# A change to a kernel

A Trainium2 kernel in raw Bass. Each change is traced through the code before it is run; then its result is given, and at the end why.

## The inputs

The reference program's inputs, by name, type and shape:

~~~text
x: float32 [4, 256, 256]
ctx_2048: float32 [4, 64, 256]
L0_attn_w_qkv: float32 [256, 768]
L0_attn_b_qkv: float32 [768]
L0_attn_w_o: float32 [256, 256]
L0_xattn_ln_w: float32 [256]
L0_xattn_ln_b: float32 [256]
L0_xattn_wq: float32 [2048, 256]
L0_xattn_wq_scale: float32 []
L0_xattn_q_in_scale: float32 [256]
L0_xattn_wqx: float32 [2048, 256]
L0_xattn_wqx_scale: float32 []
L0_xattn_qx_in_scale: float32 [256]
L0_xattn_wk: float32 [1024, 256]
L0_xattn_wk_scale: float32 []
L0_xattn_k_in_scale: float32 [256]
L0_xattn_wv: float32 [1024, 256]
L0_xattn_wv_scale: float32 []
L0_xattn_v_in_scale: float32 [256]
L0_xattn_w_kv_x: float32 [2048, 256]
L0_xattn_qln_w: float32 [128]
L0_xattn_qln_b: float32 [128]
L0_xattn_kln_w: float32 [128]
L0_xattn_kln_b: float32 [128]
L0_xattn_qxln_w: float32 [128]
L0_xattn_qxln_b: float32 [128]
L0_xattn_kxln_w: float32 [128]
L0_xattn_kxln_b: float32 [128]
L0_xattn_wproj: float32 [256, 4096]
L0_xattn_proj_w_scale: float32 []
L0_xattn_proj_in_scale: float32 []
L0_xattn_proj_smooth: float32 [4096]
L0_ffn_w_gate: float32 [256, 64]
L0_ffn_w_shared_up: float32 [256, 128]
L0_ffn_w_shared_down: float32 [64, 256]
L0_ffn_w_up: float32 [64, 256, 64]
L0_ffn_w_down: float32 [64, 32, 256]
L1_attn_Wq: float32 [256, 2048]
L1_attn_bq: float32 [2048]
L1_attn_Wcmp: float32 [256, 1]
L1_attn_bcmp: float32 [1]
L1_attn_Wk: float32 [256, 128]
L1_attn_bk: float32 [128]
L1_attn_Wv: float32 [256, 128]
L1_attn_bv: float32 [128]
L1_attn_Wlk: float32 [256, 2048]
L1_attn_blk: float32 [2048]
L1_attn_Wlv: float32 [256, 2048]
L1_attn_blv: float32 [2048]
L1_attn_qn_w: float32 [128]
L1_attn_kn_w: float32 [128]
L1_attn_Wo: float32 [2048, 256]
L1_attn_bo: float32 [256]
L1_xattn_context_lens: int32 [1]
L1_xattn_Wq: float32 [256, 256]
L1_xattn_bq: float32 [256]
L1_xattn_gq: float32 [256]
L1_xattn_Wk: float32 [256, 256]
L1_xattn_bk: float32 [256]
L1_xattn_gk: float32 [256]
L1_xattn_Wv: float32 [256, 256]
L1_xattn_bv: float32 [256]
L1_xattn_Wk_img: float32 [256, 256]
L1_xattn_bk_img: float32 [256]
L1_xattn_gk_img: float32 [256]
L1_xattn_Wv_img: float32 [256, 256]
L1_xattn_bv_img: float32 [256]
L1_xattn_Wo: float32 [256, 256]
L1_xattn_bo: float32 [256]
L1_ffn_W_router: float32 [8, 256]
L1_ffn_W_sgate: float32 [1, 256]
L1_ffn_Ws_gate_up: float32 [256, 1408]
L1_ffn_Ws_down: float32 [704, 256]
L1_ffn_We_gate_up: float32 [8, 256, 352]
L1_ffn_We_down: float32 [8, 176, 256]
~~~

## The kernel

This version passes the check below. Parts that the changes do not touch are left out, as marked.

~~~python
from contextlib import ExitStack
import concourse.bass as bass
from concourse import mybir
F32 = mybir.dt.float32
BF16 = mybir.dt.bfloat16
U16 = mybir.dt.uint16
U32 = mybir.dt.uint32
F32R = mybir.dt.float32r
ALU = mybir.AluOpType
ACT = mybir.ActivationFunctionType
AX_X = mybir.AxisListType.X
P = 128
B = 4
S = 256
H = 256
NT = S // P
HC = H // P
SC = 64
# ... lines 19 to 21 left out
N_WORK = 16100
N_CONSTS = 1988
N_BIG = 24576
N_SIDE = 8448
AT_D = 6656
BLOCK, NBLOCK, RING = 2048, 20, 3
# ... lines 28 to 30 left out
AT_SIDE = AT_BIG + N_BIG
AT_REST = AT_SIDE + N_SIDE
AT_RING = AT_SIDE + 4360
AT_ROOM = AT_RING + RING * BLOCK
N_ALL = 57048
HIGH = 0xFFFFF000
class Carve:
    def __init__(self, arena, at=0, end=None):
        self.arena, self.at, self.end = arena, at, end or arena.shape[1]
    def f32(self, *shape):
        n = 1
        for d in shape:
            n *= d
        ap = self.arena[:, self.at:self.at + n]
        self.at += n
        assert self.at <= self.end, (self.at, self.end)
        if len(shape) == 1:
            return ap
        names = "abcd"[:len(shape)]
        return ap.rearrange(f"p ({' '.join(names)}) -> p {' '.join(names)}", **dict(zip(names, shape)))
# ... lines 51 to 65 left out
def norm_out(nc, g, after, ps_y, x, r, st, mv, tiles, var_ready, scale=None):
# ... lines 67 to 69 left out
        after(nc.vector.scalar_tensor_tensor(out=r, in0=ps_y, scalar=scale, in1=x, op0=ALU.mult, op1=ALU.add))
# ... lines 71 to 73 left out
        last = nc.vector.bn_stats(st[:, t, :], r[:, t, :])
    after(last)
    for t in range(tiles):
        last = nc.vector.bn_aggr(mv[:, t, :], st[:, t, :])
    after(last)
    nc.vector.tensor_tensor(mv[:, :, 1], mv[:, :, 1], g.eps[:, 0:tiles], ALU.add).then_inc(var_ready, 1)
def norm_end(nc, g, r, mv, rstd, dst, tiles):
# ... lines 81 to 85 left out
    return nc.gpsimd.tensor_tensor(dst, r, each(rstd), ALU.mult)
class Stage:
    def __init__(self, tensor, scalar, vector, gpsimd):
        self.tensor, self.scalar, self.vector, self.gpsimd = tensor, scalar, vector, gpsimd
# ... lines 90 to 95 stand in the diff
    xt_ps, xt_ready, qk_ps, q_ready, k_ready, v_ps, v_ready, bq_ready = g.sems(
        "a_xt_ps a_xt a_qk_ps a_q a_k a_v_ps a_v a_bq")
    sc_ps, mx_ready, p_ready, pt_ps, pt_ready, o_ps, cx_ready, cw_ps, cn_ready, ct_ps, ct_ready = g.sems(
        "a_sc a_mx a_p a_pt_ps a_pt a_o a_cx a_cw a_cn a_ct_ps a_ct")
    y_ps, y_taken, var_ready, room_free = g.sems("a_y a_y_taken a_var a_room")
    high_ready, high_sent, low_ready, *sent = g.sems("a_high a_high_copied a_low a_sent0 a_sent1 a_sent2")
    xT = w.f32(HC, S)
    qT = w.f32(4, S)
# ... lines 104 to 107 left out
    pT = w.f32(2, 384)
    cx = w.f32(4, S)
    rs = w.f32(2, NT, NH // 2)
# ... lines 111 to 115 left out
    bq = w.f32(4)
# ... lines 117 to 132 left out
    def by_head(rows, chunks=2):
# ... lines 134 to 148 left out
            def turn(b):
                pe.wait_ge(g.x_loaded if b == 0 else g.x_rest, 16)
                if b:
                    pe.wait_ge(v_ready, NT * (2 * b))
                x = rows_of(g, b, NT)
                for c in range(HC):
                    for t in range(NT):
                        last = nc.tensor.transpose(ps[:, 5, c * S + t * P:c * S + (t + 1) * P],
                                                   x[:, t, c * P:(c + 1) * P], ident)
                last.then_inc(xt_ps, 1)
# ... lines 159 to 249 left out
            def project(b):
                pe.wait_ge(ct_ready, b + 1)
                if b + 2 < B:
                    pe.wait_ge(xt_ready, b + 3)
                elif b + 2 == B:
                    pe.wait_ge(v_ready, NT * 2 * B)
                else:
                    pe.wait_ge(y_taken, b)
                for t in range(NT):
                    for k in range(HC):
                        last = nc.tensor.matmul(ps[:, 5, t * H:(t + 1) * H], ctxT[:, k, t * P:(t + 1) * P], wo[:, k, :],
                                                start=k == 0, stop=k == HC - 1)
                last.then_inc(y_ps, 1)
# ... lines 263 to 368 left out
            def after(_):
                nc.vector.drain()
# ... lines 371 to 485 left out
FC = 17
FROWS = [P] * 16 + [64]
FN = sum(FROWS)
HB = 2
HT = 4
HS = HT * P
def ffn(nc, g, pre, layer, rows_ready=None):
    ps = g.ps
# ... lines 494 to 501 left out
    NW = COPIES * GAP
# ... lines 503 to 508 left out
    g_ps, u_ps, s_ps, sg_ready, gu_ready, h_ready, y_ps, var_ready, room_free, lg_less, sel_ready = g.sems(
        " ".join(pre + n for n in "g u s sg gu h y var room lg_less sel".split()))
    r = w_r.f32(HT, H)
    xT = w_x.f32(HC, HS)
# ... lines 513 to 516 left out
    wt = w_wt.f32(HT, NW)
    tmp = w_tmp.f32(HT, NR)
    st, mv, rstd = w_tmp.f32(HT, 6), w_tmp.f32(HT, 2), w_tmp.f32(HT)
    rest = w_rest.f32(HS)
# ... lines 521 to 533 left out
    def tensor(pe):
# ... lines 535 to 582 left out
        def spread(b, c):
            m = FROWS[c]
            out, cols = ps[0:m, 4 + c % 2, :], slice(c * P, c * P + m)
# ... lines 586 to 591 left out
            if c >= 2:
                pe.wait_ge(h_ready, b * FC + c - 1)
# ... lines 594 to 598 left out
        def down(b, t):
            piece, first, bank = [(i, at, bank) for i, (half, at, tiles, bank) in enumerate(pieces)
                                  if half == b and at <= t < at + tiles][0]
            for c in range(FC):
                m = FROWS[c]
                if t == 0:
                    pe.wait_ge(h_ready, b * FC + c + 1)
# ... lines 606 to 611 stand in the diff
        yield
        pe.wait_ge(in_loaded, 32)
        logits(0)
        yield
        for b in range(HB):
# ... lines 617 to 635 left out
            if FC - 1 < SPREAD:
                spread(b, FC - 1)
# ... lines 638 to 653 stand in the diff
            for c in range(HC):
                last = nc.scalar.activation(xT[:, c, :], ps[:, banks(0)[0] + c, :], ACT.Copy)
# ... lines 656 to 687 left out
    def vector(dve):
        def after(_):
            nc.vector.drain()
# ... lines 691 to 802 left out
        for b in range(HB):
# ... lines 804 to 821 left out
            if b + 1 < HB:
                tokens_in(b + 1)
                output(0)
                if layer:
                    less_max(b + 1)
                choose(b + 1)
# ... lines 828 to 842 stand in the diff
            sp.wait_ge(room_free, n + 2)
# ... lines 844 to 850 stand in the diff
def prep_xattn0(nc, g, part):
    names = (("q",), ("qx",), ("k", "kx"), ("v",))[part]
    for n in names:
# ... lines 854 to 861 left out
        if n != "v":
            for k in range(HC):
                cols = w[:, k, 0:heads * P].rearrange("p (h d) -> p h d", d=P)
# ... lines 865 to 879 left out
def xattn0(nc, g):
    NH, G, HG = 16, 8, 4
    ps, w, w2, w3 = g.ps, Carve(g.work, 0, N_WORK - 4 - 3072), Carve(g.big, 8 * BLOCK), Carve(g.room)
    wkx = g.b_w["kx"][0]
    ident = g.ident
    SOURCES = "q qx k v".split()
# ... lines 886 to 890 left out
    pj_ps, ring_out, sq_ready, ms_ready, rr_ready, qn_ready, tq_ps = g.sems(
        "b_pj b_ring_out b_sq b_ms b_rr b_qn b_tq")
# ... lines 893 to 900 left out
    qT = w.f32(2, HG, S)
    qn = w.f32(2, HG * P)
    sq = w.f32(2, HG * P)
    pr = w.f32(2, 512)
    pT = w.f32(2, 512)
    ybf = w.bf16(2, 512)
    mbf = w.bf16(2, 512)
    sp = w.f32(2, 512)
    yin = w.bf16(2, HC * S)
    nmx = w.f32(2, 8)
    rs = w.f32(2, 8)
# ... lines 912 to 917 left out
    kT = w2.f32(G, S)
# ... lines 919 to 926 left out
    NTASK = len(tasks)
    NSLOT = B * NTASK
    pair_end = [n for n, (kind, h) in enumerate(tasks) if kind == "x" or h % 2]
    NPAIR = len(pair_end)
# ... lines 931 to 958 left out
    normed = [n for n, u in enumerate(units) if u[1] in ("q", "qx", "k", "kx")]
# ... lines 960 to 1027 left out
        def turn(n):
            pe.wait_ge(qn_ready, norm_of[n] + 1)
            for i in range(HG):
                last = nc.tensor.transpose(ps[:, BANK[n % 3], i * P:(i + 1) * P],
                                           qn[:, norm_of[n] % 2, i * P:(i + 1) * P], ident)
            last.then_inc(tq_ps, 1)
# ... lines 1034 to 1134 left out
        def squares(n):
            i = norm_of[n]
            act.wait_ge(pj_ps, n + 1)
            if i >= 2:
                act.wait_ge(ms_ready, i - 1)
            nc.scalar.activation(sq[:, i % 2, :], ps[:, BANK[n % 3], :], ACT.Square).then_inc(sq_ready, 1)
# ... lines 1141 to 1244 left out
        def after(_):
            nc.vector.drain()
# ... lines 1247 to 1253 left out
        def unit_normed(n):
            i = norm_of[n]
            dve.wait_ge(rr_ready, i + 1)
            if i >= 2:
                dve.wait_ge(tq_ps, i - 1)
            nc.vector.tensor_tensor(qn[:, i % 2, :].rearrange("p (h d) -> p h d", h=HG),
                                    ps[:, BANK[n % 3], :].rearrange("p (h d) -> p h d", h=HG),
                                    rr[:, i % 2, :].unsqueeze(2).to_broadcast([P, HG, P]),
                                    ALU.mult).then_inc(qn_ready, 1)
# ... lines 1263 to 1405 left out
    used = {"proj": (cq_used, (B - 1) * NPAIR + of_head + 1), "ring": (pj_ps, len(units)), "all": (cq_used, B * NPAIR)}
    return Stage(tensor, scalar, vector, gpsimd), sync, used, rows_normed
def fp8_step(nc, after, y, m):
# ... lines 1409 to 1417 stand in the diff
    folded, y_taken, wl_ps, wl_ready, we_ready, ent_ready, c_ps, c_in, csq, cms, crr, cn, cr, cv_ready = g.sems(
        " ".join("d_" + n for n in "folded y_taken wl_ps wl we ent c_ps c_in csq cms crr cn cr cv".split()))
    pj_ps, pj_out, sq_ready, ms_ready, rr_ready, qn_ready, qr_ready, wl_in, cv_in, ring_ps, ring_out = g.sems(
        " ".join("d_" + n for n in "pj pj_out sq ms rr qn qr wl_in cv_in ring_ps ring_out".split()))
    sc_ps, sm_ready, p_ready, pn_ready, xs_ready, xe_ready, xm_ready, xr_ready, xn_ready, o_ps, cx_ready, cx_used = g.sems(
# ... lines 1423 to 1447 stand in the diff
    st, mv, rstd = w.f32(NT, 6), w.f32(NT, 2), w.f32(NT)
    KINDS = ("q", "q", "k", "k", "v", "v")
    NU = 4 * len(KINDS)
# ... lines 1451 to 1453 left out
    NTASK = 3 * NH // 2
    NPAIR = NH // 2
# ... lines 1456 to 1459 left out
    before = [(0, "t", 0), (0, "u", 0), (0, "u", 1), (0, "c", 0), (0, "u", 2), (0, "u", 3)]
# ... lines 1461 to 1488 left out
    LAST_TURNED = max(u for u in range(NU) if unit_of(u)[0] != "v")
    place = {e: i for i, e in enumerate(before + [e for slot in range(NSLOT) for e in ring(slot)])}
    BANK = (2, 5)
    PJ_BANK = (4, 7)
# ... lines 1493 to 1501 left out
    def rotate_unit(eng, u):
# ... lines 1503 to 1509 stand in the diff
            n = b * NU + u
            if n >= 2:
                pe.wait_ge(pj_out, n - 1)
            if b and u == 0:
# ... lines 1514 to 1520 stand in the diff
            b, kind, j = e
# ... lines 1522 to 1537 left out
            if n >= 2:
                pe.wait_ge(ring_out, n - 1)
            for a, tile in enumerate(src):
                last = nc.tensor.transpose(ps[:, BANK[n % 2], a * P:(a + 1) * P], tile, ident)
# ... lines 1542 to 1548 stand in the diff
            pe.wait_ge(ent_ready, b + 1)
            for i, wt in enumerate((wck, wcv)):
                for c in range(HC):
# ... lines 1552 to 1579 stand in the diff
                pe.wait_ge(ring_out, place[b, "c", 0] + 1)
# ... lines 1581 to 1587 left out
            nc.tensor.matmul(bank[:, NC + P:512], q[:, P:S], kk, start=False, stop=True).then_inc(sc_ps, 1)
        def values(b, m):
            pe.wait_ge(ring_out, place[b, "x", m] + 1)
# ... lines 1591 to 1594 left out
            if m % 2 == 0:
                pe.wait_ge(pj_out, b * NU + 6 * (m // 2) + 6)
            for i in range(2):
                h = 2 * m + i
# ... lines 1599 to 1606 stand in the diff
            pe.wait_ge(cx_ready, b * NPAIR + m + 1)
# ... lines 1608 to 1617 left out
        for slot in range(NSLOT):
# ... lines 1619 to 1640 left out
            if b is not None and b + 1 < B and n == E_SLOT:
                pe.wait_ge(pj_out, b * NU + n + FIRST_UNITS)
                entries(b + 1)
            if slot == LAST - 3:
                pe.wait_ge(pj_out, B * NU)
                next(ahead)
            elif slot in (LAST - 2, LAST - 1):
                next(ahead)
            elif slot == LAST + 2:
                pe.wait_ge(p_ready, B * NH)
# ... lines 1651 to 1657 stand in the diff
            if b * 16 + i >= 2:
                act.wait_ge(ms_ready, b * 16 + i - 1)
            nc.scalar.activation(sq[:, i % 2, :], qs[:, u % 3, :], ACT.Square).then_inc(sq_ready, 1)
        def turned(e):
            b, kind, j = e
            n = place[e]
# ... lines 1664 to 1670 stand in the diff
                ins = nc.scalar.activation(kT[:, 0, :, 0:NC], bank[:, 0:NC].unsqueeze(1).to_broadcast([P, HG, NC]),
                                           ACT.Copy, scale=gain[:, 1:2])
            elif kind == "u":
                what, t, k, _, _ = unit_of(j)
# ... lines 1675 to 1681 stand in the diff
                if b * NH + j >= 4:
                    act.wait_ge(o_ps, b * NPAIR + j // 2 - 1)
                ins = nc.scalar.activation(pT[:, j % 4, :], bank[:, 0:384], ACT.Copy)
            else:
                if b * NPAIR + j >= 2:
                    act.wait_ge(o_ps, b * NPAIR + j - 1)
                ins = nc.scalar.activation(pTs[:, j % 2, :], bank[:, 0:256], ACT.Copy)
            ins.then_inc(ring_out, 1)
        def entries_again(b):
            if b:
                act.wait_ge(sc_ps, b * NH)
            act.wait_ge(ring_out, place[b, "c", 0] + 1)
            nc.scalar.activation(kT[:, 1, :, 0:NC], kT[:, 0, :, 0:NC], ACT.Copy).then_inc(ck_ready, 1)
        def entry_exps(s):
            act.wait_ge(wl_ready, s + 1)
            nc.scalar.activation(wl, wl, ACT.Exp).then_inc(we_ready, 1)
        def entry_squares(s):
            act.wait_ge(c_in, s + 1)
            nc.scalar.activation(csqr, cks, ACT.Square, accum_out=css).then_inc(csq, 1)
        def heads(b, h):
# ... lines 1702 to 1709 left out
            nc.scalar.activation(pr[:, h % 2, 0:P], ps[:, h % 2, NC:NC + P], ACT.Exp,
                                 bias=nmx[:, h % 2, 0:1], accum_out=rs[:, h % 2, 0:1])
            nc.scalar.activation(pr[:, h % 2, P:384], ps[:, h % 2, 2 * NC + P:512], ACT.Exp,
                                 bias=nmx[:, h % 2, 1:2], accum_out=rs[:, h % 2, 1:2])
# ... lines 1714 to 1730 stand in the diff
            if bm is not None:
# ... lines 1732 to 1738 left out
            first = [e for e in ring(slot) if slot % 3 == 2 and e[1] in "tuc"]
# ... lines 1740 to 1751 left out
            if bm is not None:
# ... lines 1753 to 1755 left out
                nc.scalar.activation(cx[:, m % 2].rearrange("p i s -> p (i s)"), ps[:, 3, :],
# ... lines 1757 to 1772 stand in the diff
            dve.wait_ge(pj_ps, n + 1)
# ... lines 1774 to 1780 stand in the diff
            if prev:
                dve.wait_ge(ring_ps, place[prev[-1] // NU, "u", prev[-1] % NU] + 1)
            nc.vector.tensor_tensor(qs[:, u % 3, :], ps[:, PJ_BANK[u % 2], :],
                                    (bq if kind == "q" else blk)[:, k % 4 * 512:(k % 4 + 1) * 512],
                                    ALU.add).then_inc(pj_out, 1)
        def norm_in(b, u):
            i = unit_of(u)[3]
            dve.wait_ge(sq_ready, b * 16 + i + 1)
            after(nc.vector.tensor_reduce(ss[:, i % 2, :], sq[:, i % 2, :].rearrange("p (h d) -> p h d", h=HG),
                                          AX_X, ALU.add))
            nc.vector.tensor_scalar(ss[:, i % 2, :], ss[:, i % 2, :], 1.0 / P, EPS_RMS,
                                    ALU.mult, ALU.add).then_inc(ms_ready, 1)
        def unit_normed(b, u):
            i = unit_of(u)[3]
            dve.wait_ge(rr_ready, b * 16 + i + 1)
            rows = qs[:, u % 3, :].rearrange("p (h d) -> p h d", h=HG)
            nc.vector.tensor_tensor(rows, rows, rr[:, i % 2, :].unsqueeze(2).to_broadcast([P, HG, P]),
                                    ALU.mult).then_inc(qn_ready, 1)
        w4 = wl.rearrange("p (c i) -> p c i", i=RATIO)
        def entry_logits(s):
            dve.wait_ge(wl_ps, s + 1)
            if s >= 2:
                dve.wait_ge(room_free, s - 1)
            nc.vector.tensor_scalar(wl, ps[:, PJ_BANK[1], 0:S], bcmp, None, ALU.add).then_inc(wl_in, 1)
            nc.vector.drain()
        def entry_less_max():
            after(nc.vector.tensor_reduce(lmax, w4, AX_X, ALU.max))
            nc.vector.tensor_tensor(w4, w4, lmax.unsqueeze(2).to_broadcast([P, NC, RATIO]),
                                    ALU.subtract).then_inc(wl_ready, 1)
        def entry_shares(s):
            dve.wait_ge(we_ready, s + 1)
            after(nc.vector.tensor_reduce(lmax, w4, AX_X, ALU.add))
# ... lines 1813 to 1819 stand in the diff
                nc.vector.tensor_copy(ent[:, :, NC:P], ent[:, :, 0:NC]).then_inc(ent_ready, 1)
        def entries_in(s):
            dve.wait_ge(c_ps, s + 1)
            nc.vector.tensor_tensor(cks, ps[:, PJ_BANK[1], 0:P], bck, ALU.add).then_inc(c_in, 1)
            nc.vector.tensor_tensor(cvn, ps[:, PJ_BANK[1], P:2 * P], bcv, ALU.add).then_inc(cv_in, 1)
        def entries_meansq(s):
            dve.wait_ge(csq, s + 1)
            nc.vector.tensor_scalar(css, css, 1.0 / P, EPS_RMS, ALU.mult, ALU.add).then_inc(cms, 1)
        def entries_normed(s):
            dve.wait_ge(crr, s + 1)
            nc.vector.tensor_scalar(cks, cks, crs, None, ALU.mult).then_inc(cn, 1)
# ... lines 1831 to 1869 left out
        def add_x(b):
            dve.wait_ge(cx_used, b * NPAIR + NPAIR)
            dve.wait_ge(xbo_ready, b + 1)
            nc.vector.tensor_tensor(r, ps[:, 6, :].rearrange("p (t n) -> p t n", t=NT), r,
# ... lines 1874 to 1900 stand in the diff
            if coming and n == E_SLOT + 1:
                entries_in(b + 1)
# ... lines 1903 to 1932 left out
            if slot - LAST in (-2, -1, 0, 1, 2, 3):
                next(ahead)
# ... lines 1935 to 1941 stand in the diff
            nc.gpsimd.tensor_tensor(rr[:, i % 2, :], ss[:, i % 2, :], g.minus_half[:, 0:HG],
                                    ALU.pow).then_inc(rr_ready, 1)
        def rotated_at(b, u):
            kind, t, k, i, _ = unit_of(u)
            pool.wait_ge(qn_ready, b * 16 + i + 1)
            rotate_unit(nc.gpsimd, u).then_inc(qr_ready, 1)
        def entries_root(s):
            pool.wait_ge(cms, s + 1)
            nc.gpsimd.tensor_tensor(crs, css, g.minus_half[:, 0:1], ALU.pow).then_inc(crr, 1)
# ... lines 1951 to 1965 stand in the diff
            for what in (spx, rep):
                rows = what[:, m % 2, :].rearrange("p (a c) -> p a c", c=NC)
# ... lines 1968 to 1973 left out
        def sparse_out(b, m):
            pool.wait_ge(xr_ready, b * NPAIR + m + 1)
            rows = spx[:, m % 2, :].rearrange("p (a c) -> p a c", c=NC)
            nc.gpsimd.tensor_tensor(rows, rows, srs[:, m % 2, :].unsqueeze(2).to_broadcast([P, 4, NC]),
                                    ALU.mult).then_inc(xn_ready, 1)
        def add_bias(b):
            if b + 1 < B:
# ... lines 1981 to 1986 stand in the diff
            pool.wait_ge(var_ready, b + 1)
            norm_end(nc, g, r, mv, rstd, rows_of(g, b, NT), NT).then_inc(room_free, 1)
# ... lines 1989 to 2017 left out
    used = [(pj_out, B * NU), (ring_out, place[B - 1, "u", LAST_TURNED] + 1), (xbo_ready, B)]
# ... lines 2019 to 2025 stand in the diff
        "e_xt_ps e_xt e_q_ps e_q_in e_ss e_ms e_rq e_qp e_qt_ps e_qt")
    k_ps, v_ps, v_in, k_in, kss, kms, krq, kp_ready, kt_ps, kt_ready, kp_cleared, cleared, v_cleared = g.sems(
        "e_k_ps e_v_ps e_v_in e_k_in e_kss e_kms e_krq e_kp e_kt_ps e_kt e_kp_cleared e_cleared e_v_cleared")
# ... lines 2029 to 2052 stand in the diff
    def bank2(i):
        return ps[:, i:i + 2, :].rearrange("p a n -> p (a n)")
# ... lines 2055 to 2201 left out
        def squares(rows, room, sums, done):
            for t in range(NT):
                last = nc.scalar.activation(room[:, t, :], rows[:, t, :], ACT.Square, accum_out=sums[:, t:t + 1])
            last.then_inc(done, 1)
# ... lines 2206 to 2262 left out
        def after(_):
            nc.vector.drain()
# ... lines 2265 to 2411 left out
        self.nc, self.ctx, self.of_part = nc, ctx, None
    def sems(self, names):
        if self.of_part is not None:
            new = [self.nc.alloc_semaphore(name=n) for n in names.split()]
            self.of_part += new
            return new
        return [self.ctx.enter_context(self.nc.semaphore(n)) for n in names.split()]
def build(nc, d, out):
    with ExitStack() as ctx:
# ... lines 2421 to 2423 left out
        g.ps = ctx.enter_context(nc.psum_tensor("ps", [P, 8, 512], F32))
        def at(name, cols, first, dt=F32):
            return nc.alloc_sbuf_tensor_at(name, [P, cols], dt, offset=base + 4 * first)
# ... lines 2427 to 2430 left out
        g.work = g.x_and_work[:, B * NT * H:]
        g.big = at("big", N_BIG, AT_BIG)
        g.side = at("side", N_SIDE, AT_SIDE)
        consts = at("consts", N_CONSTS, 0)
        g.sel_r = at("sel_r", FN, AT_REST, F32R)
        g.halves = at("halves", HS, AT_REST + FN, F32R)
# ... lines 2437 to 2442 stand in the diff
        cc = Carve(consts)
        g.ident = cc.f32(P)
        g.minus_half, g.eps = cc.f32(8), cc.f32(8)
        g.high_bits = g.room[:, N_ALL - AT_ROOM - 1:].bitcast(U32)
# ... lines 2447 to 2469 left out
        for layer in range(2):
# ... lines 2471 to 2480 left out
        def load_xattn0(sp):
            s = g.b_loaded
            sp.dma_start(g.b_w["q"][0], rearr(d["b_wq"], HC)).then_inc(g.b_w_loaded[0], 16)
            for j, n in enumerate("q qx k v".split()):
                sp.dma_start(g.b_ins[:, j, :], d["b_ins_" + n]).then_inc(s, 16)
                sp.dma_start(g.b_ws[:, j:j + 1], d["b_ws_" + n].partition_broadcast(P)).then_inc(s, 16)
# ... lines 2487 to 2491 left out
            for j, n in enumerate(("in", "w")):
                sp.dma_start(g.b_out_scale[:, j:j + 1], d["b_ps_" + n].partition_broadcast(P)).then_inc(s, 16)
            for n, loaded in zip("qx k kx v".split(), (1, 2, 2, 3)):
# ... lines 2495 to 2521 stand in the diff
            for n, dst in zip("bq bk bv bo gq gk".split(), g.e_weights[6:]):
                sp.dma_start(dst, d["e_" + n].partition_broadcast(P)).then_inc(g.e_loaded, 16)
        def load_gates(sp, layer):
            sp.dma_start(g.ffn_weights[layer][1], rearr(d[f"f{layer}_wg"], HC)).then_inc(g.ffn_loaded[layer][0], 16)
        def load_up(sp, layer):
            sp.dma_start(g.ffn_weights[layer][2], rearr(d[f"f{layer}_wu"], HC)).then_inc(g.ffn_loaded[layer][1], 16)
        def load_experts(sp, layer):
            wr, _, _, wd, sel = g.ffn_weights[layer]
            n, (s_in, _, s_sel, s_down) = f"f{layer}_", g.ffn_loaded[layer]
            sp.dma_start(wr, rearr(d[n + "wr"], HC)).then_inc(s_in, 16)
            sp.dma_start(sel[0:(128, 96)[layer], :].bitcast(U16), d[n + "sel"]).then_inc(s_sel, 16)
# ... lines 2533 to 2535 left out
        with nc.Block() as block:
            @block.sync
            def _(sp):
# ... lines 2539 to 2550 left out
            def _(pool):
# ... lines 2552 to 2555 left out
        def part(run):
            g.of_part = []
            run()
            with nc.Block() as block:
                @block.gpsimd
                def _(pool):
                    nc.clear_and_free_semaphores(g.of_part)
            g.of_part = None
# ... lines 2564 to 2570 stand in the diff
                    load_blocks(sp, load_in_xattn0)
                    sp.wait_ge(*used["proj"])
                    load_experts(sp, 0)
                    sp.wait_ge(*used["ring"])
# ... lines 2575 to 2606 stand in the diff
                    load_xattn1(sp)
                    for signal, count in used[0:2]:
                        sp.wait_ge(signal, count)
                    e_clear(sp, d_in["zeros"])
                    sp.wait_ge(*used[2])
# ... lines 2612 to 2616 left out
                def _(pe):
# ... lines 2618 to 2623 left out
                def _(act):
# ... lines 2625 to 2630 left out
                def _(dve):
# ... lines 2632 to 2634 left out
                    rest(cross)
                    rest(experts)
                @block.gpsimd
                def _(pool):
# ... lines 2639 to 2645 stand in the diff
    import numpy as np
# ... lines 2647 to 2735 left out
~~~

## The check

Each version is built for the chip and then run in the instruction-level simulator with its race detector on. The run must end, and the outputs must be finite and agree with the reference within bounds. A version can fail by a data race, a semaphore race, a deadlock, NaN or inf, wrong values, a read of memory that it has not written, or a refusal by the build. The simulator fills memory that was never written with NaN and refuses most reads of bytes that still belong to an earlier tile. The race detector takes semaphore waits and drains, with what follows from them, as order. Queue order serves between TensorE's matmuls and transposes, except in the row-tile case below; on another engine it does not order a compute instruction's write after an earlier compute instruction's read, whatever the distance. It also counts as data races, when nothing orders them, two engines on one PSUM bank and 32-partition quadrant, reads included; two matmuls from different row tiles of one tiling mode into one bank and quadrant; and two Pool instructions in which different Q7 cores both read or both write the same 16 partitions, the cores being counted from each operand's start partition. A wait on an engine's compute instruction covers its earlier compute instructions. Most reads of SBUF or PSUM bytes last written under another tensor's name are refused, padding included.

## Change 1, to the kernel above

~~~diff
--- before.py
+++ after.py
@@ -90,6 +90,11 @@
 def rest(steps):
     for _ in steps:
         pass
+def beside(steps, others):
+    for step in steps:
+        if step == "beside":
+            next(others, None)
+    rest(others)
 def attn0(nc, g, load):
     NH, HD, STRIP = 16, 16, 32
     ps, w = g.ps, Carve(g.work)
@@ -606,6 +611,10 @@
                 last = nc.tensor.matmul(ps[:, bank, (t - first) * H:(t - first + 1) * H],
                                         hT[c][0:m, t * P:(t + 1) * P], wd[0:m, c, :],
                                         start=c == 0, stop=c == FC - 1)
+                if b and c and c % 4 == 0:
+                    if layer == 0 and t == 0 and c == 4:
+                        pe.wait_ge(h_ready, HB * FC)
+                    yield "beside"
             if t + 1 == first + pieces[piece][2]:
                 last.then_inc(y_ps, 1)
         turn_tokens(0)
@@ -638,16 +647,16 @@
             ahead = b + 1 < HB
             if b == 0:
                 pe.wait_ge(down_loaded, 32)
-            down(b, 0)
+            yield from down(b, 0)
             if ahead:
                 turn_tokens(b + 1)
-            down(b, 1)
+            yield from down(b, 1)
             if ahead:
                 logits(b + 1)
-            down(b, 2)
+            yield from down(b, 2)
             if ahead and layer == 0:
                 positions(b + 1)
-            down(b, 3)
+            yield from down(b, 3)
     def scalar(act):
         def tokens_in():
             act.wait_ge(xt_ps, 1)
@@ -828,15 +837,18 @@
                 within_capacity(b + 1)
                 output(1)
         for n in (2, 3, 4):
+            yield "beside"
             output(n)
     def gpsimd(pool):
         nc.gpsimd.sem_inc(room_free, 1)
         for n, (b, tile, tiles, _) in enumerate(pieces):
+            if b and tile == 0:
+                yield "beside"
             part = slice(tile, tile + tiles)
             pool.wait_ge(var_ready, n + 1)
             norm_end(nc, g, r[:, part], mv[:, part], rstd[:, part], rows(b, tile, tiles), tiles).then_inc(room_free, 1)
-    def gates_used(sp):
-        sp.wait_ge(h_ready, HB * FC)
+    def gates_used(sp, chunks):
+        sp.wait_ge(h_ready, FC + chunks)
     def store(sp):
         rows_to = g.out.rearrange("b (t p) n -> p (b t) n", p=P)
         for n, (b, tile, tiles, _) in enumerate(pieces):
@@ -844,7 +856,7 @@
             at = b * HT + tile
             sp.dma_start(rows_to[:, at:at + tiles], rows(b, tile, tiles)).then_inc(g.out_sent, 16)
         sp.wait_ge(g.out_sent, 16 * len(pieces))
-    return Stage(tensor, scalar, vector, gpsimd), gates_used, store
+    return Stage(tensor, scalar, vector, gpsimd), gates_used, store, (room_free, 2)
 FP8_MAX = 448.0
 FP8_STEP = 1.5 * 2.0 ** 20
 FP8_LEAST = 2.0 ** -6
@@ -1409,9 +1421,9 @@
     after(nc.vector.tensor_scalar(y, y, FP8_MAX, -FP8_MAX, ALU.min, ALU.max))
     after(nc.vector.tensor_scalar(m.bitcast(U16), y.bitcast(U16), 0x7F80, None, ALU.bitwise_and))
     return nc.vector.tensor_scalar(m, m, FP8_LEAST, FP8_STEP, ALU.max, ALU.mult)
-def attn1(nc, g):
+def attn1(nc, g, first_rows):
     NH, HG, NC, RATIO = 16, 4, 64, 4
-    ps, w = g.ps, Carve(g.work)
+    ps = g.ps
     wq, wlk, wlv, wo, wck, wcv, wcmp = g.d_w
     bq, blk, blv, bck, bcv, bcmp, rope, rope_q, rope_k, rope_c, gain, bo = g.d_v
     ident, identb = g.ident, g.identb
@@ -1423,25 +1435,29 @@
         " ".join("d_" + n for n in "sc sm p pn xs xe xm xr xn o cx cx_used".split()))
     var_ready, xbo_ready, room_free = g.sems("d_var d_xbo d_room")
     (ck_ready,) = g.sems("d_ck")
-    xT = w.f32(2, HC, S)
-    qs = w.f32(3, HG * P)
-    sq = w.f32(2, HG * P)
-    rot = w.f32(2, 2, HG * P // 2)
-    qT, kT, v = w.f32(2, HG, S), w.f32(2, HG, NC + S), w.f32(2, NT, HG * P)
+    w = Carve(g.work, 12288, 15072)
+    xT0, sq, rot = w.f32(HC, S), w.f32(2, HG * P), w.f32(2, 2, HG * P // 2)
+    crot, lmax = w.f32(2, P // 2), w.f32(NC)
+    w = Carve(g.work, 6144, 8192)
+    qs, r = w.f32(3, HG * P), w.f32(NT, H)
+    v0 = Carve(g.work, 512, 1536).f32(NT, HG * P)
+    w = Carve(g.rest)
+    kT, qT0, ent = w.f32(2, HG, NC + S), w.f32(HG, S), w.f32(HC, P)
+    w = Carve(g.work, 1536, 6144)
+    xT1, qT1, v1 = w.f32(HC, S), w.f32(HG, S), w.f32(NT, HG * P)
+    xT, qT, v = (xT0, xT1), (qT0, qT1), (v0, v1)
     pr = w.f32(2, 384)
     pT = Carve(g.big, 5120, AT_D).f32(4, 384)
     sp2 = w.f32(2, 2, 256)
     spx, rep = sp2[:, :, 0, :], sp2[:, :, 1, :]
+    w = Carve(g.work, 8192, 12288)
     pTs = w.f32(2, 256)
     cx = w.f32(2, 2, S)
-    r = w.f32(NT, H)
     wl, xw = r[:, 0, :], r[:, 1, :]
-    lmax = w.f32(NC)
-    ent = w.f32(HC, P)
-    cks, csqr, crot = w.f32(P), w.f32(P), w.f32(2, P // 2)
     w = Carve(g.big, AT_D + 17152)
     cvp = w.f32(2, P)
     cvn = w.f32(P)
+    cks, csqr = w.f32(P), w.f32(P)
     nmx, rs = w.f32(2, 2), w.f32(2, 2)
     v8, top, srs = w.f32(2, 4, 8), w.f32(2, 4), w.f32(2, 4)
     ss, rr, css, crs = w.f32(2, HG), w.f32(2, HG), w.f32(1), w.f32(1)
@@ -1503,7 +1519,7 @@
         kind, t, k, i, _ = unit_of(u)
         return rotate(eng, qs[:, u % 3, :].rearrange("p (h d) -> p h d", h=HG),
                       (rope_q if kind == "q" else rope_k)[:, t, :], rot[:, i % 2], HG)
-    def tensor(pe, ahead):
+    def tensor(pe, ahead=None):
         def project(b, u):
             kind, t, k, _, _ = unit_of(u)
             wt = {"q": wq, "k": wlk, "v": wlv}[kind]
@@ -1514,7 +1530,7 @@
                 pe.wait_ge(ring_out, place[b, "t", 0] + 1)
             cols = slice(k % 4 * 512, (k % 4 + 1) * 512)
             for c in range(HC):
-                last = nc.tensor.matmul(ps[:, PJ_BANK[u % 2], :], xT[:, b % 2, c, t * P:(t + 1) * P], wt[:, c, cols],
+                last = nc.tensor.matmul(ps[:, PJ_BANK[u % 2], :], xT[b % 2][:, c, t * P:(t + 1) * P], wt[:, c, cols],
                                         start=c == 0, stop=c == HC - 1)
             last.then_inc(pj_ps, 1)
         def turn(e):
@@ -1542,7 +1558,7 @@
             last.then_inc(ring_ps, 1)
         def entry_weights(b):
             for c in range(HC):
-                last = nc.tensor.matmul(ps[:, PJ_BANK[1], 0:S], wcmp[:, c, :], xT[:, b % 2, c, :],
+                last = nc.tensor.matmul(ps[:, PJ_BANK[1], 0:S], wcmp[:, c, :], xT[b % 2][:, c, :],
                                         start=c == 0, stop=c == HC - 1)
             last.then_inc(wl_ps, 1)
         def entries(b):
@@ -1552,28 +1568,44 @@
                     last = nc.tensor.matmul(ps[:, PJ_BANK[1], i * P:(i + 1) * P], ent[:, c, :], wt[:, c, :],
                                             start=c == 0, stop=c == HC - 1)
             last.then_inc(c_ps, 1)
-        pe.wait_ge(g.d_loaded, g.d_loads * 16)
-        turn(before[0])
-        pe.wait_ge(ring_out, 1)
-        entry_weights(0)
-        project(0, 0)
-        pe.wait_ge(wl_in, 1)
-        project(0, 1)
-        pe.wait_ge(pj_out, 2)
-        entries(0)
-        project(0, 2)
-        turn(before[1])
-        pe.wait_ge(cv_in, 1)
-        project(0, 3)
-        turn(before[2])
-        turn(before[3])
-        project(0, 4)
-        turn(before[4])
-        project(0, 5)
-        turn(before[5])
+        def first_steps():
+            pe.wait_ge(g.d_loaded, g.d_loads * 16)
+            pe.wait_ge(*first_rows)
+            turn(before[0])
+            yield
+            pe.wait_ge(ring_out, 1)
+            entry_weights(0)
+            project(0, 0)
+            yield
+            pe.wait_ge(wl_in, 1)
+            project(0, 1)
+            yield
+            yield
+            pe.wait_ge(pj_out, 2)
+            entries(0)
+            yield
+            project(0, 2)
+            yield
+            turn(before[1])
+            yield
+            pe.wait_ge(cv_in, 1)
+            project(0, 3)
+            yield
+            turn(before[2])
+            yield
+            turn(before[3])
+            project(0, 4)
+            yield
+            turn(before[4])
+            yield
+            project(0, 5)
+            yield
+            turn(before[5])
+        if ahead is None:
+            return first_steps()
         def scores(b, n):
             h = head_of(n)
-            q, kk = qT[:, h // 4 % 2, h % 4, :], kT[:, h // 4 % 2, h % 4, :]
+            q, kk = qT[h // 4 % 2][:, h % 4, :], kT[:, h // 4 % 2, h % 4, :]
             if h % 4 == 0:
                 pe.wait_ge(ring_out, place[b, "u", 6 * (h // 4) + 3] + 1)
             if h == 0:
@@ -1599,8 +1631,8 @@
                 out = ps[:, 3, i * S:(i + 1) * S]
                 cols = slice((h % 4) * P, (h % 4 + 1) * P)
                 nc.tensor.matmul(out, cvp[:, i, :], pTs[:, m % 2, :], start=True, stop=False)
-                nc.tensor.matmul(out, v[:, h // 4 % 2, 0, cols], pT[:, h % 4, 0:S], start=False, stop=False)
-                last = nc.tensor.matmul(out[:, P:S], v[:, h // 4 % 2, 1, cols], pT[:, h % 4, S:384],
+                nc.tensor.matmul(out, v[h // 4 % 2][:, 0, cols], pT[:, h % 4, 0:S], start=False, stop=False)
+                last = nc.tensor.matmul(out[:, P:S], v[h // 4 % 2][:, 1, cols], pT[:, h % 4, S:384],
                                         start=False, stop=True)
             last.then_inc(o_ps, 1)
         def project_out(b, m):
@@ -1651,7 +1683,7 @@
                 next(ahead)
             elif slot == LAST + 4:
                 next(ahead)
-    def scalar(act, ahead):
+    def scalar(act, ahead=None):
         def squares(b, u):
             i = unit_of(u)[3]
             act.wait_ge(pj_out, b * NU + u + 1)
@@ -1664,7 +1696,7 @@
             act.wait_ge(ring_ps, n + 1)
             bank = ps[:, BANK[n % 2], :]
             if kind == "t":
-                ins = nc.scalar.activation(xT[:, b % 2].rearrange("p c s -> p (c s)"), bank, ACT.Copy)
+                ins = nc.scalar.activation(xT[b % 2].rearrange("p c s -> p (c s)"), bank, ACT.Copy)
             elif kind == "c":
                 if b:
                     act.wait_ge(sc_ps, b * NH - 4)
@@ -1675,7 +1707,7 @@
                 if 4 * b + k >= 2 and what == "q" and t == 0:
                     act.wait_ge(sc_ps, b * NH + 4 * (k - 1))
                 first = t * P + (0 if what == "q" else NC)
-                dst = (qT if what == "q" else kT)[:, k % 2, :, first:first + P]
+                dst = (qT[k % 2] if what == "q" else kT[:, k % 2])[:, :, first:first + P]
                 ins = nc.scalar.activation(dst, bank.rearrange("p (h s) -> p h s", h=HG), ACT.Copy,
                                            scale=gain[:, 0:1] if what == "q" else gain[:, 1:2])
             elif kind == "l":
@@ -1714,17 +1746,20 @@
             dst = spx[:, h // 2 % 2, :].rearrange("p (t i c) -> p t i c", t=NT, i=2)[:, :, h % 2, :]
             nc.scalar.activation(dst, ps[:, h % 2, 0:384].rearrange("p (t c) -> p t c", t=NT)[:, :, 0:NC],
                                  ACT.Copy).then_inc(p_ready, 1)
-        turned(before[0])
-        entry_exps(0)
-        squares(0, 0)
-        squares(0, 1)
-        entry_squares(0)
-        squares(0, 2)
-        act.wait_ge(folded, 1)
-        turned(before[1])
-        squares(0, 3)
-        for e in before[2:]:
-            turned(e)
+        def first_steps():
+            turned(before[0])
+            entry_exps(0)
+            squares(0, 0)
+            squares(0, 1)
+            entry_squares(0)
+            squares(0, 2)
+            act.wait_ge(folded, 1)
+            turned(before[1])
+            squares(0, 3)
+            for e in before[2:]:
+                turned(e)
+        if ahead is None:
+            return first_steps()
         for slot in range(NSLOT):
             b, n = at_slot(slot, 0)
             bm, m = pair_behind(slot, 2)
@@ -1757,16 +1792,9 @@
                                      ACT.Copy).then_inc(cx_ready, 1)
             if slot - LAST in (-2, -1, 0, 3, 4):
                 next(ahead)
-    def vector(dve, ahead):
+    def vector(dve, ahead=None):
         def after(_):
             nc.vector.drain()
-        dve.wait_ge(g.d_rows_loaded, g.d_row_loads * 16)
-        for t in range(NT):
-            nc.vector.tensor_tensor(rope_q[:, t, :], rope[:, t, :], rope[:, 3, :], ALU.mult)
-            nc.vector.tensor_tensor(rope_k[:, t, :], rope[:, t, :], rope[:, 4, :], ALU.mult)
-        nc.vector.tensor_tensor(rope_c, rope[:, 2, :], rope[:, 4, :], ALU.mult)
-        nc.vector.tensor_scalar(gain[:, 0:1], gain[:, 0:1], P ** -0.5, None, ALU.mult)
-        nc.vector.memset(cvp, 0.0).then_inc(folded, 1)
         def bias_in(b, u):
             kind, t, k, i, j = unit_of(u)
             n = b * NU + u
@@ -1774,7 +1802,7 @@
             if kind == "v":
                 if 4 * b + k >= 2 and t == 0:
                     dve.wait_ge(o_ps, b * NPAIR + 2 * (k - 1))
-                nc.vector.tensor_tensor(v[:, k % 2, t, :], ps[:, PJ_BANK[u % 2], :], blv[:, k % 4 * 512:(k % 4 + 1) * 512],
+                nc.vector.tensor_tensor(v[k % 2][:, t, :], ps[:, PJ_BANK[u % 2], :], blv[:, k % 4 * 512:(k % 4 + 1) * 512],
                                         ALU.add).then_inc(pj_out, 1)
                 return
             prev = [x for x in range(n) if x % 3 == n % 3 and unit_of(x % NU)[0] != "v"]
@@ -1813,7 +1841,7 @@
             after(nc.vector.reciprocal(lmax, lmax))
             after(nc.vector.tensor_tensor(w4, w4, lmax.unsqueeze(2).to_broadcast([P, NC, RATIO]), ALU.mult))
         def entry_sums(s, c):
-            after(nc.vector.tensor_tensor(xw, xT[:, s % 2, c, :], wl, ALU.mult))
+            after(nc.vector.tensor_tensor(xw, xT[s % 2][:, c, :], wl, ALU.mult))
             after(nc.vector.tensor_reduce(ent[:, c, 0:NC], xw.rearrange("p (c i) -> p c i", i=RATIO),
                                           AX_X, ALU.add))
             if c == HC - 1:
@@ -1874,27 +1902,40 @@
                                     ALU.add).then_inc(y_taken, 1)
             nc.vector.drain()
             norm_stats(nc, g, after, r, st, mv, NT, var_ready)
-        entry_logits(0)
-        entry_less_max()
-        dve.wait_ge(g.d_bias_loaded[0], 16)
-        bias_in(0, 0)
-        entry_shares(0)
-        for c in range(HC):
-            entry_sums(0, c)
-        bias_in(0, 1)
-        norm_in(0, 0)
-        unit_normed(0, 0)
-        entries_in(0)
-        dve.wait_ge(g.d_bias_loaded[1], 16)
-        bias_in(0, 2)
-        entries_meansq(0)
-        entries_normed(0)
-        for u in (1, 2, 3):
-            norm_in(0, u)
-            unit_normed(0, u)
-            if u == 2:
-                dve.wait_ge(g.d_bias_loaded[2], 16)
-            bias_in(0, u + 2)
+        def first_steps():
+            dve.wait_ge(g.d_rows_loaded, g.d_row_loads * 16)
+            for t in range(NT):
+                nc.vector.tensor_tensor(rope_q[:, t, :], rope[:, t, :], rope[:, 3, :], ALU.mult)
+                nc.vector.tensor_tensor(rope_k[:, t, :], rope[:, t, :], rope[:, 4, :], ALU.mult)
+            nc.vector.tensor_tensor(rope_c, rope[:, 2, :], rope[:, 4, :], ALU.mult)
+            nc.vector.tensor_scalar(gain[:, 0:1], gain[:, 0:1], P ** -0.5, None, ALU.mult)
+            nc.vector.memset(cvp, 0.0).then_inc(folded, 1)
+            entry_logits(0)
+            entry_less_max()
+            dve.wait_ge(g.d_bias_loaded[0], 16)
+            bias_in(0, 0)
+            entry_shares(0)
+            for c in range(HC):
+                entry_sums(0, c)
+            bias_in(0, 1)
+            norm_in(0, 0)
+            unit_normed(0, 0)
+            entries_in(0)
+            dve.wait_ge(g.d_bias_loaded[1], 16)
+            bias_in(0, 2)
+            entries_meansq(0)
+            entries_normed(0)
+            for u in (1, 2, 3):
+                norm_in(0, u)
+                unit_normed(0, u)
+                if u == 2:
+                    dve.wait_ge(g.d_bias_loaded[2], 16)
+                bias_in(0, u + 2)
+                if u == 2:
+                    yield
+        if ahead is None:
+            return first_steps()
+        dve.wait_ge(g.d_rest_loaded, 64)
         for slot in range(NSLOT):
             b, n = at_slot(slot, 0)
             coming = b is not None and b + 1 < B
@@ -1935,7 +1976,7 @@
             bm, m = pair_behind(slot, 7)
             if bm is not None and m == NPAIR - 1:
                 add_x(bm)
-    def gpsimd(pool, ahead):
+    def gpsimd(pool, ahead=None):
         def unit_at(b, u):
             kind, t, k, i, _ = unit_of(u)
             pool.wait_ge(ms_ready, b * 16 + i + 1)
@@ -1951,15 +1992,18 @@
         def entries_rotated(s):
             pool.wait_ge(cn, s + 1)
             rotate(nc.gpsimd, cks.unsqueeze(1), rope_c, crot, 1).then_inc(cr, 1)
-        unit_at(0, 0)
-        rotated_at(0, 0)
-        entries_root(0)
-        unit_at(0, 1)
-        rotated_at(0, 1)
-        entries_rotated(0)
-        for u in (2, 3):
-            unit_at(0, u)
-            rotated_at(0, u)
+        def first_steps():
+            unit_at(0, 0)
+            rotated_at(0, 0)
+            entries_root(0)
+            unit_at(0, 1)
+            rotated_at(0, 1)
+            entries_rotated(0)
+            for u in (2, 3):
+                unit_at(0, u)
+                rotated_at(0, u)
+        if ahead is None:
+            return first_steps()
         def sparse_in(b, m):
             pool.wait_ge(p_ready, b * NH + 2 * m + 2)
             tops = top[:, m % 2, :].unsqueeze(2).to_broadcast([P, 4, NC])
@@ -1981,6 +2025,8 @@
                 pool.wait_ge(ent_ready, b + 2)
             if b:
                 nc.gpsimd.drain()
+            else:
+                pool.wait_ge(g.d_rest_loaded, 64)
             nc.gpsimd.tensor_tensor(r, rows_of(g, b, NT), bo.unsqueeze(1).to_broadcast([P, NT, H]),
                                     ALU.add).then_inc(xbo_ready, 1)
         def norm(b):
@@ -2019,7 +2065,7 @@
     return Stage(tensor, scalar, vector, gpsimd), used, room_free, y_taken
 def xattn1(nc, g, rows_ready, bank_left):
     NH, HD, NQ = 16, 16, 4
-    ps, w = g.ps, Carve(g.work)
+    ps = g.ps
     wq, wk, wv, wo, condT, condT2, bq, bk, bv, bo, gq, gk = g.e_weights
     ident = g.ident
     xt_ps, xt_ready, q_ps, q_in, ss_ready, ms_ready, rq_ready, qp_ready, qt_ps, qt_ready = g.sems(
@@ -2029,24 +2075,28 @@
     sc_ps, sm_ready, p_ready, pt_ps, pt_ready, o_ps, ctx_ready, ct_ps, ct_ready = g.sems(
         "e_sc e_sm e_p e_pt_ps e_pt e_o e_ctx e_ct_ps e_ct")
     y_ps, y_taken, var_ready, xbo_ready, normed = g.sems("e_y e_y_taken e_var e_xbo e_normed")
+    w = Carve(g.work, 12288, 15072)
     xT = w.f32(HC, S)
     qs = w.f32(NT, H)
     sq = w.f32(NT, H)
+    qp = w.f32(NT, NH * 32)
     ss, rq, kssum, krs = w.f32(NT), w.f32(NT), w.f32(NT), w.f32(NT)
-    qp = w.f32(NT, NH * 32)
+    w = Carve(g.work, 6144, 7680)
     qT = w.f32(NQ, S)
+    ksq = w.f32(NT, H)
     w2 = Carve(g.big, 12096, 18944)
     kT = w2.f32(NQ, B * 4 * SC)
     v = w2.f32(B * H)
-    ks, ksq = w2.f32(NT, H), w.f32(NT, H)
+    ks = w2.f32(NT, H)
     kp = w2.f32(NT, NH * 32)
-    w = Carve(g.work, 8712)
-    mx, rs = w.f32(NT, NH), w.f32(NT, NH)
+    w = Carve(g.work, 8192, 12288)
     pr = w.f32(NT, NH * SC)
     pT = w.f32(NH * SC)
     ctx = w.f32(NT, H)
     ctxT = w.f32(HC, S)
+    w = Carve(g.work, 15072)
     r = w.f32(NT, H)
+    mx, rs = w.f32(NT, NH), w.f32(NT, NH)
     st, mv, rstd = w.f32(NT, 6), w.f32(NT, 2), w.f32(NT)
     def both(row):
         return row.unsqueeze(1).to_broadcast([P, NT, H])
@@ -2437,6 +2487,7 @@
         g.ring = at("ring", RING * BLOCK, AT_RING, F32R)
         g.wproj = at("wproj", 8 * BLOCK, AT_BIG, F32R)
         g.room = at("room", N_ALL - AT_ROOM, AT_ROOM)
+        g.rest = at("rest", N_ALL - AT_REST, AT_REST)
         g.xq = at("xq", 4 * HC * S, AT_X + B * NT * H + N_WORK - 4 - 3072, F32R)
         g.cq = at("cq", 4 * S, AT_X + B * NT * H + N_WORK - 4 - 1024, F32R)
         g.blocks = nc.dram_tensor("blocks", (NBLOCK, P, BLOCK), F32).ap()
@@ -2495,27 +2546,35 @@
                 sp.dma_start(g.b_w[n][0], rearr(d["b_w" + n], HC)).then_inc(g.b_w_loaded[loaded], 16)
             sp.dma_start(g.b_wproj, rearr(d["b_wproj"], 32)).then_inc(g.b_w_loaded[4], 16)
             sp.dma_start(g.condT2, rearr(d["condT2"], HC)).then_inc(g.b_w_loaded[3], 16)
-        fd, fs = Carve(g.big, AT_D), Carve(g.side)
+        fd = Carve(g.big, AT_D)
         g.d_w = ([fd.f32(HC, 2048) for _ in range(3)] + [fd.f32(16, H)] + [fd.f32(HC, P) for _ in range(3)])
-        bias = [fs.f32(2048) for _ in range(3)] + [fs.f32(P) for _ in range(2)] + [fs.f32(1)]
-        g.d_v = bias + [fs.f32(5, P), fs.f32(NT, P), fs.f32(NT, P), fs.f32(P), fs.f32(2), fs.f32(H)]
-        g.d_loaded, g.d_rows_loaded, *g.d_bias_loaded = g.sems("d_loaded d_rows_loaded d_bq d_blk d_blv")
-        g.d_loads, g.d_row_loads = 7, 3 + 4
+        bias = [Carve(g.side, FN * i).f32(2048) for i in range(3)]
+        fs = Carve(g.side, FN * 3)
+        rope, rope_q, rope_k, rope_c = fs.f32(5, P), fs.f32(NT, P), fs.f32(NT, P), fs.f32(P)
+        bias += [fs.f32(P) for _ in range(2)] + [fs.f32(1)]
+        g.d_v = bias + [rope, rope_q, rope_k, rope_c, fs.f32(2), Carve(g.side, FN * 3 + 13 * P).f32(H)]
+        g.d_loaded, g.d_rows_loaded, g.d_rest_loaded, *g.d_bias_loaded = g.sems(
+            "d_loaded d_rows_loaded d_rest_loaded d_bq d_blk d_blv")
+        g.d_loads, g.d_row_loads = 7, 3 + 3
         def load_attn1(sp):
             s = g.d_loaded
             for n, dst in zip("wq wlk wlv wo wck wcv wcmp".split(), g.d_w):
                 sp.dma_start(dst, rearr(d["d_" + n], 16 if n == "wo" else HC)).then_inc(s, 16)
         def load_attn1_rows(sp):
             s = g.d_rows_loaded
-            rope, gain, bo = g.d_v[6], g.d_v[10], g.d_v[11]
+            rope, gain = g.d_v[6], g.d_v[10]
             for n, dst in zip("bcmp bck bcv".split(), (bias[5], bias[3], bias[4])):
                 sp.dma_start(dst, d["d_" + n].partition_broadcast(P)).then_inc(s, 16)
             sp.dma_start(rope[:, 0:3, :], d["rope"]).then_inc(s, 16)
             sp.dma_start(rope[:, 3:5, :], d["d_gains"].partition_broadcast(P)).then_inc(s, 16)
             sp.dma_start(gain, d["d_gain"]).then_inc(s, 16)
-            sp.dma_start(bo, d["d_bo"].partition_broadcast(P)).then_inc(s, 16)
             for n, dst, loaded in zip("bq blk blv".split(), bias, g.d_bias_loaded):
-                sp.dma_start(dst, d["d_" + n].partition_broadcast(P)).then_inc(loaded, 16)
+                sp.dma_start(dst[:, 0:1536], d["d_" + n][0:1536].partition_broadcast(P)).then_inc(loaded, 16)
+        def load_attn1_rest(sp):
+            s = g.d_rest_loaded
+            for n, dst in zip("bq blk blv".split(), bias):
+                sp.dma_start(dst[:, 1536:2048], d["d_" + n][1536:2048].partition_broadcast(P)).then_inc(s, 16)
+            sp.dma_start(g.d_v[11], d["d_bo"].partition_broadcast(P)).then_inc(s, 16)
         def load_xattn1(sp):
             for n, dst in zip("wq wk wv wo condT condT2".split(), g.e_weights):
                 sp.dma_start(dst, rearr(d[n if n[0] == "c" else "e_" + n], HC)).then_inc(g.e_loaded, 16)
@@ -2564,7 +2623,11 @@
         part(lambda: attn0(nc, g, load_xattn0))
         def middle_stages():
             b, load_blocks, used, normed = xattn0(nc, g)
-            c, gates_used, _ = ffn(nc, g, "c_", 0, normed)
+            c, gates_used, _, c_rows = ffn(nc, g, "c_", 0, normed)
+            here, g.of_part = g.of_part, []
+            attention = attn1(nc, g, c_rows)
+            g.kept, g.of_part = g.of_part, here
+            g.attention, d = attention, attention[0]
             with nc.Block() as block:
                 @block.sync
                 def _(sp):
@@ -2575,32 +2638,37 @@
                     load_up(sp, 0)
                     sp.wait_ge(*used["all"])
                     load_attn1(sp)
-                    gates_used(sp)
+                    gates_used(sp, 13)
                     load_attn1_rows(sp)
+                    gates_used(sp, FC)
+                    load_attn1_rest(sp)
                 @block.tensor
                 def _(pe):
-                    ahead = c.tensor(pe)
+                    ahead, first = c.tensor(pe), d.tensor(pe)
                     b.tensor(pe, ahead)
-                    rest(ahead)
+                    beside(ahead, first)
                 @block.scalar
                 def _(act):
                     ahead = c.scalar(act)
                     b.scalar(act, ahead)
                     rest(ahead)
+                    d.scalar(act)
                 @block.vector
                 def _(dve):
-                    ahead = c.vector(dve)
+                    ahead, first = c.vector(dve), d.vector(dve)
                     b.vector(dve, ahead)
-                    rest(ahead)
+                    beside(ahead, first)
                 @block.gpsimd
                 def _(pool):
                     b.gpsimd(pool)
-                    c.gpsimd(pool)
+                    for _ in c.gpsimd(pool):
+                        d.gpsimd(pool)
         d_in = d
         def last_stages():
-            d, used, d_rows, d_left = attn1(nc, g)
+            g.of_part += g.kept
+            d, used, d_rows, d_left = g.attention
             e, e_rows, e_clear = xattn1(nc, g, d_rows, d_left)
-            f, _, store = ffn(nc, g, "f_", 1, e_rows)
+            f, _, store, _ = ffn(nc, g, "f_", 1, e_rows)
             with nc.Block() as block:
                 @block.sync
                 def _(sp):
@@ -2639,7 +2707,7 @@
                     cross = e.gpsimd(pool)
                     d.gpsimd(pool, cross)
                     rest(cross)
-                    f.gpsimd(pool)
+                    rest(f.gpsimd(pool))
         part(middle_stages)
         part(last_stages)
 def bf16_bits(constants, width):
~~~

### Trace

1. The diff in order.
- `beside` steps a second generator at each "beside".
- FFN `down` becomes a generator that yields at c=4,8,12,16 when b=1, with one wait `h_ready >= 34`. The vector side yields before `output(2..4)`, and gpsimd yields before b=1 tile 0.
- `gates_used` takes a chunk count, and `ffn` also returns `(room_free, 2)`.
- `attn1` buffers move to work 512..1536, 1536.., 6144..8192, 8192.., 12288..15072, to the new tensor `rest`, and to the tail of `big`.
- The `attn1` prologue becomes `first_steps` on four engines. `d_rest_loaded` is new.
- `xattn1` buffers move.
- `side` is carved again, and the row loads are split.
- `attn1` is built in the middle part, with its semaphores in `g.kept`.

2. Generators and closures. Does `d.tensor(pe)` emit code before `return first_steps()`? Only nested functions stand before it. `turn`, `project`, `entry_weights` and `entries` are all defined above the return. ACT's and Pool's `first_steps` hold no yield, so they run at the call. The vector one is a generator, stepped by `beside`. The second call passes `ahead`, so the prologue is not emitted twice.

3. Are all PE steps reached, and in time? `down(1,t)` yields 4 times for each of 4 tiles, 16 in all, against 12 yields plus a tail, 13 steps. t=0 runs the turn, weights+project 0, project 1, and an empty step. t=1 runs entries, project 2, turn(before[1]), project 3. t=2 runs turn(before[2]), turn(before[3])+project 4, turn(before[4]), project 5. t=3, c=4 runs turn(before[5]). `rest(others)` mops up the remainder.

4. Deadlock? DVE's first step runs before `output(2)` and ends with `bias_in(0,4)`, which needs project 4 (PE t=2, c=8). PE up to there needs `wl_in 1`, `pj_out 2`, `ent_ready 1`, `cv_in 1` and `pj_out 3`, all from that same DVE step. `down` contains no wait on `output`, so PE does not need `output(2)`. turn(before[4]) is unit 2, and its norm lies before DVE's yield. turn(before[5]) is unit 3, whose norm comes after `output(2)`. `output(2)` needs `y_ps`=3, raised when the first b=1 piece ends. Five pieces over eight tiles, with `for n in (2,3,4)` for b=1, put three pieces in four tiles, so the first ends at t=1 at the latest. PE reaches turn(before[5]) at t=3. No cycle.

5. Pool stops before n=2 and runs `unit_at(0,0)`..`rotated_at(0,3)`. Unit 3 needs DVE's second step, which is after `output(2)`. Pool has by then raised `room_free` to 3 (initial 1, pieces 0 and 1). Could `output(2)` want more? It rewrites tiles whose previous user is a b=0 piece, and those are normed. Its own wait line is left out. `output(3)` comes after DVE's second step, which lets Pool go on.

6. qs reuse: `bias_in(0,3)` uses slot 0 again and waits for `ring_ps` of (0,u,0), place 1, so 2. PE issues that turn at step 7, before project 3 at step 8. Consistent.

7. First read of x rows: `pe.wait_ge(*first_rows)` is `room_free >= 2`, that is piece 0 normed. `store` uses `n + 2` for the same count. Two b=0 pieces over four tiles leave piece 0 two tiles if split evenly; the list itself is left out.

8. The side arena. FN=16*128+64=2112, and 4*FN=8448=N_SIDE, which fits four weight rows (two for gates, two for up). `gates_used(sp, 13)` waits 17+13=30, so chunks 0..12, columns 0..1663, are spent. Biases write 0:1536 in rows 0, 1 and 2. Row 3 takes rope 640, rope_q 256, rope_k 256, rope_c 128, bck and bcv 256, bcmp 1, gain 2: 1539, below 1664. `bo` starts at 13*128=1664 and is loaded after the wait for 34, as are the columns 1536:2048. No live weight is overwritten.

9. Load counts. Rows: bcmp, bck, bcv, rope, d_gains, gain are 6, and `3 + 3` matches. Rest: bq, blk, blv, bo are 4*16=64. First units have k=0, hence columns 0:512. The later columns are read by DVE after its wait for 64. Pool reads `bo` in `add_bias(0)` after its own wait.

10. Space. Work 12288: 512+1024+1024+128+64=2752 of 2784. Work 6144: 1536+512=2048, exact. `rest`: 2560+1024+256=3840. With x and work following the consts, AT_REST is 1992+2048+16100+4+24576+8448=53168, so `rest` has 3880 columns. `high_bits` is its last column, untouched. Big tail: weights 12288+4096+768=17152, so 768 remain from 23808. cvp 256, cvn 128, cks and csqr 256, small ones 106, stats 18 make 764.

11. Does `rest` destroy `sel_r` and `halves` (0..2624)? For layer 0, `h_ready >= 34` precedes every d instruction on PE, and spreads are finished then. Layer 1 does not use them. `ring` and `room` already overlap those bytes during xattn0, and `ffn` has `sel_ready` for layer 0's `sel_r`. The write of `halves` is left out.

12. PSUM. d uses banks 2, 5 (ring) and 4, 7 (projection). Gate, up and spread banks are free at 34, because h is made from them. The banks of b=1 pieces are left out, so an overlap with 7 or 5 cannot be excluded or shown. Entries in bank 7 come after `pj_out >= 2`, which frees project 1's bank.

13. xattn1. Work 12288: 3*512+1024+8=2568. Work 6144: 1024+512=1536, ending at 7680, exactly where d's `r` begins, so `r` survives for `add_x`. `pr` at 8192 lies over d's pTs and cx. Its writer follows e's score matmuls. Whether these follow the last `project_out` stands on lines left out. The big carve ends at 12096+4096+1024+512+1024=18752, below 18944.

14. Semaphores. `here, g.of_part = g.of_part, []` keeps d's semaphores out of the middle clear, and `g.of_part += g.kept` clears them at the end. `room_free` of c is waited on only in the middle block, before its clear. `d_rest_loaded` is made outside any part. Counts carry over unchanged between blocks.

15. Forecast. No printed line gives a fault, and the sizes fit to within a few columns. The riskiest new access is the attention's writes to PSUM and `rest` while FFN half 1 still runs `down`. `pe.wait_ge(h_ready, HB * FC)` closes the gate and spread side of it. The unseen piece banks and FFN work offsets leave a residual chance of a race. A pass is the likelier result.

Verdict before the run: it passes the check (chance of passing: 69 in 100).

### Result

The version passed the check. It also gave the right result on a Trainium2 chip.

## Why change 1 passed

A near version failed with a semaphore race:

~~~text
SemaphoreRace: SP (I-2737) increments semaphore 124:d_rows_loaded from 96 to 112 and is not ordered after DVE (I-10155)'s wait for it >= 96, which can be met by SP (I-2724) (incremented it to 16), SP (I-2725) (incremented it to 32), SP (I-2726) (incremented it to 48), SP (I-2727) (incremented it to 64), SP (I-2728) (incremented it to 80), SP (I-2729) (incremented it to 96) and also by SP (I-2725) (incremented it to 32), SP (I-2726) (incremented it to 48), SP (I-2727) (incremented it to 64), SP (I-2728) (incremented it to 80), SP (I-2729) (incremented it to 96) and this update: on hardware the wait may pass after either.
~~~

From that version to this one:

~~~diff
--- before.py
+++ after.py
@@ -1904,5 +1904,5 @@
             norm_stats(nc, g, after, r, st, mv, NT, var_ready)
         def first_steps():
-            dve.wait_ge(g.d_rows_loaded, (g.d_row_loads - 1) * 16)
+            dve.wait_ge(g.d_rows_loaded, g.d_row_loads * 16)
             for t in range(NT):
                 nc.vector.tensor_tensor(rope_q[:, t, :], rope[:, t, :], rope[:, 3, :], ALU.mult)
@@ -1936,6 +1936,5 @@
         if ahead is None:
             return first_steps()
-        for loaded in g.d_bias_loaded:
-            dve.wait_ge(loaded, 32)
+        dve.wait_ge(g.d_rest_loaded, 64)
         for slot in range(NSLOT):
             b, n = at_slot(slot, 0)
@@ -2028,5 +2027,5 @@
                 nc.gpsimd.drain()
             else:
-                pool.wait_ge(g.d_rows_loaded, g.d_row_loads * 16)
+                pool.wait_ge(g.d_rest_loaded, 64)
             nc.gpsimd.tensor_tensor(r, rows_of(g, b, NT), bo.unsqueeze(1).to_broadcast([P, NT, H]),
                                     ALU.add).then_inc(xbo_ready, 1)
@@ -2555,6 +2554,7 @@
         bias += [fs.f32(P) for _ in range(2)] + [fs.f32(1)]
         g.d_v = bias + [rope, rope_q, rope_k, rope_c, fs.f32(2), Carve(g.side, FN * 3 + 13 * P).f32(H)]
-        g.d_loaded, g.d_rows_loaded, *g.d_bias_loaded = g.sems("d_loaded d_rows_loaded d_bq d_blk d_blv")
-        g.d_loads, g.d_row_loads = 7, 3 + 4
+        g.d_loaded, g.d_rows_loaded, g.d_rest_loaded, *g.d_bias_loaded = g.sems(
+            "d_loaded d_rows_loaded d_rest_loaded d_bq d_blk d_blv")
+        g.d_loads, g.d_row_loads = 7, 3 + 3
         def load_attn1(sp):
             s = g.d_loaded
@@ -2572,7 +2572,8 @@
                 sp.dma_start(dst[:, 0:1536], d["d_" + n][0:1536].partition_broadcast(P)).then_inc(loaded, 16)
         def load_attn1_rest(sp):
-            for n, dst, loaded in zip("bq blk blv".split(), bias, g.d_bias_loaded):
-                sp.dma_start(dst[:, 1536:2048], d["d_" + n][1536:2048].partition_broadcast(P)).then_inc(loaded, 16)
-            sp.dma_start(g.d_v[11], d["d_bo"].partition_broadcast(P)).then_inc(g.d_rows_loaded, 16)
+            s = g.d_rest_loaded
+            for n, dst in zip("bq blk blv".split(), bias):
+                sp.dma_start(dst[:, 1536:2048], d["d_" + n][1536:2048].partition_broadcast(P)).then_inc(s, 16)
+            sp.dma_start(g.d_v[11], d["d_bo"].partition_broadcast(P)).then_inc(s, 16)
         def load_xattn1(sp):
             for n, dst in zip("wq wk wv wo condT condT2".split(), g.e_weights):
~~~

The easiest place to break was the split of the row loads. Nine loads are issued after `gates_used(sp, 13)`, six of them on `g.d_rows_loaded` and three on the bias semaphores, and the remaining columns and `bo` after `gates_used(sp, FC)`. Between them SP waits only for `h_ready`, which does not order it after DVE's wait for `g.d_rows_loaded`.

In the near version `bo` incremented `g.d_rows_loaded` as a seventh load, while DVE waited for `(g.d_row_loads - 1) * 16` = 96. The message shows exactly this: SP's update from 96 to 112 is not ordered after DVE's wait for 96. Six increments meet that wait, or five of them plus the late one. The late bias columns likewise raised `g.d_bias_loaded` to 32 behind waits for 16; the message does not name them, so a fault there is only likely.

The rule comes from the message, and the Trainium skill's DMA page agrees: when DMAs in flight share a semaphore, a later one's early completions can fill an earlier count. Here only six loads increment `g.d_rows_loaded`, as `g.d_row_loads = 7, 3 + 3` counts them, so 96 is the semaphore's final value. `s = g.d_rest_loaded` carries the four late loads, and DVE and Pool wait for the full 64.

The trace in hindsight. The forecast was right. Step 9 decided it: 6 × 16 = 96 and 4 × 16 = 64 match the waits. It checked totals, though, and did not say that a wait below a shared semaphore's final value races when a later increment is ordered neither after the wait nor after the increments it counts, which is the near version's fault.



Step 7 assumed an even split of the first pieces. Step 11 did not see how `halves` is written, step 12 the FFN piece banks, nor step 13 the order of e's scores after the last `project_out`. The pass settles these doubts for the simulator, and the right chip result agrees for that run.

To carry over. When a group of DMA loads is split so that some are issued later, check that each wait asks for the final count of its semaphore, or that the later increments are ordered after the wait or after the increments that it counts. Matching totals alone do not show this.
